# A change to a kernel

A Trainium2 kernel in raw Bass. Each change is traced through the code before it is run; then its result is given, and at the end why.

## The inputs

From the reference program:

~~~python
kernel_name = 'mk_adaln_d2_jaxref_r8_3ee3b4'
~~~

The reference program's inputs, by name, type and shape:

~~~text
L0_attn_x: float32 [1, 2048, 256]
L0_attn_Wq: float32 [256, 256]
L0_attn_bq: float32 [256]
L0_attn_Wk: float32 [256, 256]
L0_attn_bk: float32 [256]
L0_attn_Wv: float32 [256, 256]
L0_attn_bv: float32 [256]
L0_ffn_router_w: float32 [8, 256]
L0_ffn_gate_w: float32 [8, 256, 176]
L0_ffn_up_w: float32 [8, 256, 176]
L0_ffn_down_w: float32 [8, 176, 256]
L0_ffn_s_gate_w: float32 [256, 352]
L0_ffn_s_gate_b: float32 [352]
L0_ffn_s_up_w: float32 [256, 352]
L0_ffn_s_up_b: float32 [352]
L0_ffn_s_down_w: float32 [352, 256]
L0_ffn_s_down_b: float32 [256]
L0_c: float32 [1, 256]
L0_wmod: float32 [256, 1536]
L1_attn_A_l: float32 [32, 32]
L1_attn_r_l: float32 [1]
L1_attn_B_l: float32 [32, 32]
L1_attn_C_l: float32 [32, 32]
L1_ffn_weight: float32 [256, 256]
L1_ffn_bias: float32 [256]
L1_c: float32 [1, 256]
L1_wmod: float32 [256, 1536]
~~~

## The kernel

This version passes the check below. Parts that the changes do not touch are left out, as marked.

~~~python
from contextlib import ExitStack
import concourse.bass as bass
import numpy as np
from concourse import mybir
F32 = mybir.dt.float32
BF16 = mybir.dt.bfloat16
F32R = mybir.dt.float32r
ALU = mybir.AluOpType
ACT = mybir.ActivationFunctionType
AX = mybir.AxisListType
P = 128
T, D = 2048, 256
KT = D // P
NT = T // P
CH = 512
NC = T // CH
TPC = CH // P
H, DH = 16, 16
G = 4
NG = H // G
NU = NC * NG
MT = T // P
# ... lines 23 to 29 left out
GP = G // 2
# ... lines 31 to 33 left out
VW = 32
E, I, SI = 8, 176, 352
# ... lines 36 to 52 left out
TURN_MAX = MT + 1 - LEAD
MI = G * TPC
def build(nc, x_in, wq, bq, wk, bk, wv, bv, routerT, gate_w, up_w, down_w, sg_w, sg_b, su_w, su_b,
# ... lines 56 to 69 left out
    with ctx:
# ... lines 71 to 93 left out
        rec = new("rec", [P, TPC, G])
# ... lines 95 to 101 left out
        q_reg = region(4 * G * CH * 2)
        qp_reg = region(KT * 3 * T * 2)
        p_reg = region(2 * G * CH * 4)
        e_reg = region(8192)
        v_reg = region(MT * H * VW * 4)
        hT = at("hT", [P, KT, T], F32, hT_reg)
        kst = at("kst", [P, HP, T], F32R, k_reg)
        qst = at("qst", [P, 4, GP, CH], F32R, q_reg)
        xh = at("xh", [P, 2, TPC, D], F32, q_reg)
        q32 = at("q32", [P, 2, CH], F32, q_reg + 8192)
        parts = at("parts", [P, SLOTS, 2, CH], F32R, qp_reg)
        prob = at("prob", [P, 2, G, CH], F32, p_reg)
        o_sb = at("o_sb", [P, CH], F32, e_reg)
        o_tm = at("o_tm", [P, TPC, G, VW], F32, e_reg + 2048)
        att_u = at("att_u", [P, TPC, G, DH], F32, e_reg + 4096)
        xt = at("xt", [P, D], F32, e_reg + 5120)
        vp = at("vp", [P, MT, H, VW], F32, v_reg)
# ... lines 119 to 131 left out
        hTc = at("hTc", [P, KT, CH], F32, v_reg + W_B + NI * D * 4)
        hT_hi = at("hT_hi", [P, KT, T], F32R, hT_reg)
        hT_lo = at("hT_lo", [P, NC * KT * CH], F32R, q_reg)
        sig = at("sig", [P, 2, CH], F32, k3)
        hid = at("hid", [P, 2, CH], F32, k3 + 4096)
        hid_hi, hid_lo = at("hid_hi", [P, 2, CH], F32R, k3 + 8192), at("hid_lo", [P, 2, CH], F32R, k3 + 12288)
        xh1 = at("xh1", [P, TPC, D], F32, qp_reg + 14336)
        ceT = at("ceT", [3 * CR, T], BF16, qp_reg + 18432)
        h32 = [at("h32a", [P, CH], F32, qp_reg + 22528), at("h32b", [P, CH], F32, k1 + W_B)]
# ... lines 141 to 171 left out
        ps = ctx.enter_context(nc.psum_tensor("ps", [P, 8, CH], F32))
# ... lines 173 to 191 left out
        sc_ps, p_s, pv_s, o_s, oT_ps, oT_s = sem("sc_ps"), sem("p_s"), sem("pv_s"), sem("o_s"), sem("oT_ps"), sem("oT_s")
# ... lines 193 to 234 left out
        def up_piece(i):
            return slice(P * UP_PIECES[i], P * UP_PIECES[i + 1] if i + 1 < len(UP_PIECES) else IA)
        def half_tiles(h):
            return slice(END + 2 * h, END + 2 * h + 2)
# ... lines 239 to 243 left out
        def _(sp):
# ... lines 245 to 263 left out
            def load_q(g, c):
                for b in range(2):
                    for r in range(BLK):
                        row = HALF * b + DH * r
                        sp.dma_start(qst[row:row + DH, g, :, :].bitcast(F32),
                                     qd[Q_PART[r]].rearrange("(h b d) n -> b d h n", b=2, d=DH)[b][
                                         :, GP * g:GP * (g + 1), bass.ts(c, CH)]).then_inc(q_in, 16)
# ... lines 271 to 281 left out
            def store_items(lo, hi):
                for n in range(lo, hi):
# ... lines 284 to 288 left out
                    sp.dma_start((kd if which == "k" else qd)[:, P * ft:P * (ft + 1), CH * c:CH * (c + 1)]
# ... lines 290 to 311 left out
            for v in range(2, G):
# ... lines 313 to 317 left out
            for v in range(G, NU):
                c, g = v // NG, v % NG
                if v == G:
                    stored(sp, range(len(ITEMS) - SLOTS, len(ITEMS)))
                sp.wait_ge(sc_ps, G * MT * (v - NG + 1))
# ... lines 323 to 325 left out
                store_max((v - 1) % NG)
                sp.wait_ge(nm_in, 16 * MAX_LOADS * v)
                if v == G:
                    load_gate_up(wg_raw, gate_w, sg_w, ffw_in[0])
            sp.wait_ge(nm_s, NU)
            store_max(NG - 1)
            sp.wait_ge(sc_ps, G * MT * (NU - 2))
            load_gate_up(wu_raw, up_w, su_w, ffw_in[1])
            sp.wait_ge(sc_ps, G * MT * (NU - 1))
# ... lines 335 to 339 left out
            sp.wait_ge(pv_s, MT * NU)
# ... lines 341 to 353 left out
        def _(pe):
            def mod_columns(n, wmod_n, bank, cols):
                for j in cols:
# ... lines 357 to 360 left out
            def mod_row(wmod_n, cb_n, j, bank):
                for k in range(KT):
                    last = nc.tensor.matmul(ps[:, bank, :], cb_n[:, k, :], wmod_n[:, k, CH * j:CH * (j + 1)],
# ... lines 364 to 374 left out
            def project(n, ks=range(2)):
# ... lines 376 to 383 left out
                for k in ks:
                    last = nc.tensor.matmul(ps[:, 4 + n % 2, :], w[:, k, P * ft:P * (ft + 1)],
                                            hT[:, k, CH * c:CH * (c + 1)], start=k == 0, stop=k == KT - 1)
# ... lines 387 to 390 left out
                    pe.wait_ge(v_s, i - 1)
                for j in parts:
                    for k in range(KT):
                        last = nc.tensor.matmul(ps[:, 6 + i % 2, D * j:D * (j + 1)],
                                                hT[:, k, P * (2 * i + j):P * (2 * i + j + 1)], wv_sb[:, k, :],
                                                start=k == 0, stop=k == KT - 1)
                if 1 in parts:
                    last.then_inc(v_ps, 1)
            def fill(i, parts=range(2)):
                which, n = FILL[i]
                if which == "v":
                    project_v(n, parts)
                else:
                    project(n, parts)
            pe.wait_ge(consts, 1)
            transposes(0, 0)
            pe.wait_ge(mod_a, 16)
            pe.wait_ge(c_ready, 1)
            mod_columns(0, wmod_sb, 7, range(4))
            transposes(0, 1)
            pe.wait_ge(wqk_in, 32)
            project(0)
            project(1)
            transposes(0, 2)
            for n in range(2, 6):
                project(n)
            transposes(0, 3)
            for n in range(6, EASY):
                project(n)
            pe.wait_ge(mod_in, 32)
            pe.wait_ge(cb_ready, 1)
            pe.wait_ge(hT_s, KT * NC)
            for j in range(3):
                last = mod_row(wmod_sb, cb, j, j)
            last.then_inc(mrow_ps, 1)
            pe.wait_ge(mcol_ready, 1)
            mod_columns(0, wmod_sb, 7, range(6, 10))
            pe.wait_ge(wv_in, 32)
            pe.wait_ge(mcol_ready, 2)
            for i in range(AHEAD):
                fill(i)
            def maxima(g, i, p, n):
                if not isinstance(n, int) or n >= 2:
                    pe.wait_ge(mx_read, n - 1)
                a, j, m = i // (2 * TPC), i // 2 % TPC, 2 * (i % 2) + p
                for b in range(2):
                    rows = slice(HALF * b, HALF * b + KR)
                    last = nc.tensor.matmul(ps[:, 2 * p + b, :], qst[rows, g, a, P * j:P * (j + 1)],
                                            kst[rows, GP * g + a, CH * m:CH * (m + 1)], start=True, stop=True)
                last.then_inc(mx_ps, 1)
            def max_row(v, bank):
                pe.wait_ge(nmx_s, v + 1)
                nc.tensor.transpose(ps[0:MI, bank, 0:P], nmx[:], ident[:]).then_inc(nmT_ps, 1)
            def unit(u, g, ahead, first=False, beside=None, banks=(4, 5, 6)):
                pe.wait_ge(nm_in, (u + 1) * (16 * MAX_LOADS))
                for t in range(MT):
                    run = (t + LEAD < MI and ahead >= 1) or (t + LEAD >= MI and ahead >= 2)
                    nxt = t + LEAD < MI
                    i = (t + LEAD) % MI
                    v, vg = (u + 1, (g + 1) % NG) if nxt else (u + 2, (g + 2) % NG)
                    if run and i == 0:
                        pe.wait_ge(q_in, (u + 3) * (16 * LOADS))
                    pairs = v * (2 * MI) + 2 * i
                    late = t == 4 and not first
                    def score(k):
                        n = G * t + k
                        bank = banks[n % len(banks)]
                        turn_max = k == 2 and t == TURN_MAX and ahead >= 1
                        if n >= len(banks):
                            pe.wait_ge(p_s, u * (G * MT) + n - len(banks) + 1)
                        elif n == 0 and not first:
                            pe.wait_ge(p_s, u * (G * MT))
                        if turn_max:
                            max_row(u + 1, bank)
                            pe.wait_ge(nmT_s, u + 2)
                        rows = slice(HALF * (k % 2), HALF * (k % 2) + KR + NM)
                        nc.tensor.matmul(ps[:, bank, :], kst[rows, GP * g + k // 2, P * t:P * (t + 1)],
                                         qst[rows, g, k // 2, :], start=True, stop=True).then_inc(sc_ps, 1)
                    def next_maxima(p):
                        if run:
# ... lines 471 to 496 stand in the diff
                            pe.wait_ge(mx_read, pairs + 1)
                        for j in range(TPC):
                            last = nc.tensor.transpose(ps[:, 0, P * j:P * (j + 1)], o_sb[:, P * j:P * (j + 1)], ident[:])
# ... lines 500 to 510 stand in the diff
                    fill(f, (p,))
            pe.wait_ge(kst_in[0], 16 * LOADS)
            pe.wait_ge(q_in, 16 * LOADS)
            pe.wait_ge(mrow_read, 1)
            for i in range(MI):
                for p in range(2):
                    maxima(0, i, p, 2 * i + p)
                    fill_beside(i, p)
            pe.wait_ge(mx_read, 2 * MI)
            max_row(0, 2)
            pe.wait_ge(kst_in[1], 16 * LOADS)
            pe.wait_ge(q_in, 16 * LOADS * 2)
            for i in range(LEAD):
                for p in range(2):
                    if i == 0 and p == 1:
                        pe.wait_ge(nmT_s, 1)
                    maxima(1, i, p, 2 * MI + 2 * i + p)
                    fill_beside(MI + i, p)
            pe.wait_ge(vb_s, MT // 2)
            pe.wait_ge(vconst, 1)
            pe.wait_ge(kst_one, 16 * MAX_LOADS)
            pe.wait_ge(q32_s, len(ITEMS) - EASY)
            pe.wait_ge(kst_in[2], 32 * LOADS)
            unit(0, 0, 2, first=True)
            with pe.Fori(0, NC - 1) as c:
                for g in range(1, NG + 1):
                    unit(c * NG + g, g % NG, 2)
            def turn(q, ft, bank):
                pe.wait_ge(xh_s, TPC * (q + 1))
                for j in range(TPC):
                    last = nc.tensor.transpose(ps[:, bank, P * j:P * (j + 1)], xh1[:, j, P * ft:P * (ft + 1)], ident[:])
                last.then_inc(tr_ps, 1)
            def turn1(c, ft):
                if c or ft:
                    pe.wait_ge(h_full_s, KT * c + ft)
                turn(ln(1, c), ft, 1)
            def hT_pair(part, k, c):
                return (hT_hi[:, k, bass.ts(c, CH)], hT_lo[:, bass.ds((c * KT + k) * CH, CH)])[part]
            def logits(c, bank, col):
                pe.wait_ge(h_lo_s, KT * (c + 1))
                pe.wait_ge(rw_s, 2)
                for j in range(TPC):
                    n = 0
                    for k in range(KT):
                        lo_at = (c * KT + k) * CH + P * j
                        for a, b in ((hT_hi[:, k, CH * c + P * j:CH * c + P * (j + 1)], rw_hi),
                                     (hT_hi[:, k, CH * c + P * j:CH * c + P * (j + 1)], rw_lo),
                                     (hT_lo[:, lo_at:lo_at + P], rw_hi)):
                            last = nc.tensor.matmul(ps[:, bank, col + E * j:col + E * (j + 1)], a, b[:, k, :],
                                                    start=n == 0, stop=n == 3 * KT - 1)
                            n += 1
                last.then_inc(lg_ps, 1)
            def turn_combine(c, bank):
                pe.wait_ge(ce_s, c + 1)
                for j in range(TPC):
                    last = nc.tensor.matmul(ps[0:3 * CR, bank, P * j:P * (j + 1)],
                                            ce3[:, j, :, :].rearrange("p a e -> p (a e)"), ident_bf[:], start=True, stop=True)
                last.then_inc(ce_ps, 1)
            def combine_in_bank0(c):
                pe.wait_ge(oT_s, NU - 1)
                if c:
                    pe.wait_ge(ceT_s, c)
                turn_combine(c, 0)
            unit(NU - 3, 1, 2)
            def beside_last_but_one(t):
                if t >= 14:
                    turn1(0, t - 14)
            def beside_last(t):
                if t == 1:
                    logits(0, 2, 0)
                if t in (4, 5):
                    turn1(1, t - 4)
                if t == 5:
                    combine_in_bank0(0)
                if t == 7:
                    logits(1, 2, 32)
                if t in (9, 10):
                    turn1(2, t - 9)
                if t == 10:
                    combine_in_bank0(1)
                if t == 12:
                    logits(2, 2, 64)
            unit(NU - 2, 2, 1, beside=beside_last_but_one)
            unit(NU - 1, 3, 0, beside=beside_last, banks=(4, 5, 6, 3))
            PASSES = ((0, 0), (0, 1), (1, 0))
            def down(n, it, c_read):
                rows = P if it < NI - 1 else LAST
                if c_read is not None:
                    pe.wait_ge(y_read, c_read)
                for part, (a, b) in enumerate(((hid_hi, wd_hi), (hid_hi, wd_lo), (hid_lo, wd_hi))):
                    if part == 0:
                        pe.wait_ge(hid_hi_s, n + 1)
                    if part == 2:
                        pe.wait_ge(hid_lo_s, n + 1)
                    for j in range(TPC):
                        last = nc.tensor.matmul(ps[:, 6 + j // 2, D * (j % 2):D * (j % 2 + 1)],
                                                a[0:rows, it % 2, P * j:P * (j + 1)], b[0:rows, it, :],
                                                start=it == 0 and part == 0 and j % 2 == 0,
                                                stop=it == NI - 1 and part == 2, skip_group_check=True)
                last.then_inc(hid_used, 1)
            def hidden(w, b, c, it):
                rows = P if it < NI - 1 else LAST
                m = 0
                for k in range(KT):
                    for wp, hp in PASSES:
                        last = nc.tensor.matmul(ps[0:rows, b + it % 2, :], w[wp][:, k, P * it:P * it + rows],
                                                hT_pair(hp, k, c), start=m == 0, stop=m == 3 * KT - 1)
                        m += 1
                return last
            pe.wait_ge(wg_s, 2 * KT)
            pe.wait_ge(ceT_s, NC - 2)
# ... lines 622 to 628 stand in the diff
                last = nc.tensor.transpose(ps[:, 5, P * j:P * (j + 1)], o_sb[:, P * j:P * (j + 1)], ident[:])
            last.then_inc(oT_ps, 1)
            def chunk(c, beside, first=False):
                for it in range(NI):
                    n = c * NI + it
                    if not (first and it < 2):
                        pe.wait_ge(t_s, n - 1)
                    if not (first and it < 2):
                        hidden((wg_hi, wg_lo), 0, c, it).then_inc(g_ps, 1)
                    if first and it in UP_PIECES:
                        pe.wait_ge(wu_s, UP_PIECES.index(it) + 1)
                    hidden((wu_hi, wu_lo), 2, c, it).then_inc(u_ps, 1)
                    if it < IE:
                        if first and it == 0:
                            pe.wait_ge(ceT_s, 1)
                            pe.wait_ge(sel_s, 1)
                        else:
                            pe.wait_ge(full_s, c * IE + it)
                        nc.tensor.matmul(ps[:, 4, :], sel[:, P * it:P * (it + 1)], ceT[:, bass.ts(c, CH)],
                                         start=True, stop=True).then_inc(cb_ps, 1)
                    beside(c, it)
                    if first and it == 1:
                        pe.wait_ge(wd_s, 1)
                    if first and it == EARLY + 1:
                        pe.wait_ge(wd2_s, len(DOWN_PIECES))
                    if it >= 1:
                        down(n - 1, it - 1, c if it == 1 and not first else None)
                    elif not first:
                        down(n - 1, NI - 1, None)
            def combine2(c):
                pe.wait_ge(oT_s, NU)
                turn_combine(NC - 2, 5)
            def turn3(c, ft):
                if ft == 0:
                    pe.wait_ge(ceT_s, NC - 1)
                else:
                    pe.wait_ge(h_full_s, KT * (NC - 1) + 1)
                turn(ln(1, NC - 1), ft, 5)
            def logits3(c):
                pe.wait_ge(h_full_s, KT * NC)
                logits(NC - 1, 5, 0)
            def combine3(c):
                pe.wait_ge(lg_s, NC)
                turn_combine(NC - 1, 5)
            def row1(c, j):
                if j == 0:
                    pe.wait_ge(ceT_s, NC)
                    pe.wait_ge(mod1_in, 16)
                    pe.wait_ge(cb_ready, 2)
                else:
                    pe.wait_ge(row_s, j)
                mod_row(wmod1_sb, cb1, j, 5).then_inc(row_ps, 1)
            def beside_first(c, it):
                if it == 2:
                    combine2(c)
                if it in (5, 6):
                    turn3(c, it - 5)
                if it == 7:
                    logits3(c)
                if it == 8:
                    combine3(c)
                if it in (9, 10, 11):
                    row1(c, it - 9)
            chunk(0, beside_first, first=True)
            def l1_turn(c, n, ft):
                d = c - 1
                if n == 2 and ft == 0:
                    if isinstance(c, int) and c == 1:
                        pe.wait_ge(row_s, 3)
                    else:
                        pe.wait_ge(f_read, 2 * d)
                elif ft == 0:
                    pe.wait_ge(za_read, 2 * d + 2)
                    if isinstance(c, int) and c == 1:
                        pe.wait_ge(bwT_s, 1)
                else:
                    pe.wait_ge(hc_s, 4 * d + 2 * (n - 2) + 1)
                turn(ln(n, d), ft, 5)
            def l1_uw(c):
                pe.wait_ge(ux_s, 1)
# ... lines 709 to 717 left out
            def l1_attend(c, half):
                d = c - 1
                if half == 0:
# ... lines 721 to 725 left out
                for i in range(2):
                    j = 2 * half + i
# ... lines 728 to 743 left out
            def l1_feed(c, half):
                d = c - 1
                if half == 0:
# ... lines 747 to 749 left out
                for i in range(2):
                    j = 2 * half + i
# ... lines 752 to 782 left out
            for half in range(2):
                l1_feed(NC - 1, half)
# ... lines 785 to 811 left out
        def _(act):
            act.dma_start(c_col[0][:], c0.rearrange("o (k p) -> p (o k)", p=P), allow_slow_non_contiguous=True).then_inc(c0_in, 16)
            wmod_v = wmod0.rearrange("(k p) n -> p k n", p=P)
            for j in range(3):
                cols = slice(CH * j, CH * (j + 1))
                act.dma_start(wmod_sb[:, :, cols], wmod_v[:, :, cols]).then_inc(mod_in if j else mod_a, 16)
# ... lines 818 to 851 left out
            for f, (which, n) in enumerate(FILL):
                if f == BEFORE:
                    max_rows(0, 2)
                if which == "v":
                    act.wait_ge(v_ps, n + 1)
                    nc.scalar.activation(vp[:, 2 * n:2 * n + 2, :, 0:DH].rearrange("p j h d -> p (j h) d"),
# ... lines 858 to 861 left out
            def leave_output(u):
                act.wait_ge(pv_s, (u + 1) * MT)
# ... lines 864 to 874 left out
            def unit(u, first, ahead, exps={}, banks=(4, 5, 6)):
                for t in range(MT):
                    if t in exps:
                        router_exp(exps[t])
                    if t == 1 and not first:
                        leave_output(u - 1)
                    if t == 4 and not first:
                        leave_transposed(u - 1)
                    for k in range(G):
                        if k == 2 and t == TURN_MAX and ahead >= 1:
                            max_rows(u + 1, banks[(G * t + k) % len(banks)])
                        act.wait_ge(sc_ps, u * (G * MT) + G * t + k + 1)
                        if k == 0 and not (first and t < 2):
                            act.wait_ge(pv_s, u * MT + t - 1)
                        nc.scalar.activation(prob[:, t % 2, k, :], ps[:, banks[(G * t + k) % len(banks)], :], ACT.Exp,
                                             scale=DH ** -0.5).then_inc(p_s, 1)
# ... lines 891 to 903 left out
            def chunk(c, beside, first=False):
                for it in range(NI):
# ... lines 906 to 908 left out
                    if not (first and it < 2):
# ... lines 910 to 916 left out
                    if not (first and it < 2):
# ... lines 918 to 956 left out
            chunk(0, beside_first, first=True)
# ... lines 958 to 969 left out
        def _(dve):
# ... lines 971 to 1019 left out
            def modulate(c):
                for ft in range(KT):
                    dve.wait_ge(tr_ps, KT * c + ft + 1)
                    nc.vector.tensor_scalar(hT[:, ft, CH * c:CH * (c + 1)], ps[:, ft, :], mcol[0][:, 2 + ft:3 + ft],
# ... lines 1024 to 1084 left out
            def unit(u, first, ahead, beside=None):
                for t in range(MT):
# ... lines 1087 to 1096 left out
                    if t == 5 and not first:
# ... lines 1098 to 1111 left out
            def halves(c, ft, bank):
# ... lines 1113 to 1119 left out
                nc.vector.tensor_scalar(hT_hi[:, ft, CH * c:CH * (c + 1)], ps[:, bank, :], scale, shift,
# ... lines 1121 to 1156 left out
            def combine_rows(c, bank):
                dve.wait_ge(ce_ps, c + 1)
                nc.vector.tensor_copy(ceT[:, CH * c:CH * (c + 1)], ps[0:3 * CR, bank, :]).then_inc(ceT_s, 1)
            def begin_feed():
                dve.wait_ge(mcol_ready, 2)
                stored(dve, range(len(ITEMS) - SLOTS, len(ITEMS)))
                dve.wait_ge(att_s, NG * (NC - 1))
# ... lines 1164 to 1186 left out
            def up_rest(i):
                cols = up_piece(i)
                dve.wait_ge(wu_hi_s, i + 1)
                nc.vector.tensor_tensor(wu_lo[:, :, cols], wu_raw[:, :, cols], wu_hi[:, :, cols].bitcast(F32),
# ... lines 1191 to 1196 left out
            def chunk(c, beside, first=False):
                for it in range(NI):
# ... lines 1199 to 1202 left out
                    if not (first and it < 2):
# ... lines 1204 to 1270 left out
            chunk(0, beside_first, first=True)
# ... lines 1272 to 1279 left out
            def add_product(c, half, ready, read, done, row):
                d = c - 1
                dve.wait_ge(ready, 2 * d + half + 1)
                nc.vector.tensor_tensor(yt2[:], ps[:, 5, :].rearrange("p (j d) -> p j d", j=2),
                                        rows1[:, row, :].unsqueeze(1).to_broadcast([P, 2, D]), ALU.mult).then_inc(read, 1)
                dve.wait_ge(read, 2 * d + half + 1)
                xs = x_cols(d * TPC + 2 * half, 2)
                nc.vector.tensor_tensor(xs, xs, yt2[:].rearrange("p j d -> p (j d)"), ALU.add).then_inc(done, 1)
            def attend(c, half):
                dve.wait_ge(res1_s, c)
                if half:
# ... lines 1291 to 1293 left out
                add_product(c, half, za_ps, za_read, za_s, RGA)
# ... lines 1295 to 1324 left out
            def feed(c, half):
                dve.wait_ge(xb_s, c)
                if half:
# ... lines 1328 to 1330 left out
                add_product(c, half, f_ps, f_read, f_s, GB)
# ... lines 1332 to 1406 left out
            for half in range(2):
                feed(NC - 1, half)
# ... lines 1409 to 1429 left out
        def _(pool):
# ... lines 1431 to 1441 left out
            def deviation(n, c):
                q = ln(n, c)
                cols = slice(TPC * c, TPC * (c + 1)) if n == 0 else slice(0, TPC)
                mv, rs = (mv0, rs0) if n == 0 else (mv1, rs1)
                pool.wait_ge(var_s, TPC * (q + 1))
                nc.gpsimd.tensor_scalar(veps[:], mv[:, cols, 1], EPS, None, ALU.add).then_inc(veps_s, 1)
                pool.wait_ge(veps_s, q + 1)
                nc.gpsimd.tensor_tensor(rs[:, cols], veps[:], m05[:], ALU.pow).then_inc(rs_s, 1)
# ... lines 1450 to 1458 left out
            nc.gpsimd.memset(vp[:, :, :, DH + 1:VW], 0.0)
            nc.gpsimd.memset(vp[:, :, :, DH], 1.0).then_inc(vconst, 1)
# ... lines 1461 to 1468 left out
            for f, (which, n) in enumerate(FILL):
                if f == BEFORE:
                    split_max(0)
                if which == "v":
                    pool.wait_ge(v_s, n + 1)
                    v_n = vp[:, 2 * n:2 * n + 2, :, 0:DH]
# ... lines 1475 to 1485 left out
            def add_attention(u, c, g):
                pool.wait_ge(rec_s, u + 1)
                nc.gpsimd.tensor_tensor(att_u[:], o_tm[:, :, :, 0:DH], rec[:].unsqueeze(3).to_broadcast([P, TPC, G, DH]),
                                        ALU.mult).then_inc(att_step, 1)
                pool.wait_ge(att_step, u * 2 + 1)
                w = G * DH
# ... lines 1492 to 1527 left out
            def input_rest(c):
                for ft in range(KT):
                    i = KT * c + ft
                    pool.wait_ge(h_full_s, i + 1)
                    nc.gpsimd.tensor_tensor(hT_lo[:, CH * i:CH * (i + 1)], h32[ft][:],
                                            hT_hi[:, ft, CH * c:CH * (c + 1)].bitcast(F32), ALU.subtract).then_inc(h_lo_s, 1)
            for u in range(NU - 1):
# ... lines 1535 to 1539 left out
                add_attention(u, u // NG, u % NG)
# ... lines 1541 to 1545 left out
                if u == NU - NG:
                    pool.wait_ge(sc_ps, G * MT * (NU - NG + 1))
# ... lines 1548 to 1555 left out
            add_attention(NU - 1, NC - 1, NG - 1)
            pool.wait_ge(att_s, NU)
            pool.wait_ge(pv_s, MT * NU)
# ... lines 1559 to 1564 left out
            pool.wait_ge(sc_ps, G * MT * NU)
# ... lines 1566 to 1601 left out
            def end_deviation(m, h):
                i = 2 * m + h
                cols = slice(2 * h, 2 * h + 2)
                pool.wait_ge(e_var, 2 * (i + 1))
                nc.gpsimd.tensor_scalar(veps[:, cols], mv1[:, cols, 1], EPS, None, ALU.add).then_inc(e_veps, 1)
                pool.wait_ge(e_veps, i + 1)
                nc.gpsimd.tensor_tensor(rs1[:, cols], veps[:, cols], m05[:, cols], ALU.pow).then_inc(e_rs, 1)
# ... lines 1609 to 1649 left out
~~~

## The check

Each version is built for the chip and then run in the instruction-level simulator with its race detector on. The run must end, and the outputs must be finite and agree with the reference within bounds. A version can fail by a data race, a semaphore race, a deadlock, NaN or inf, wrong values, a read of memory that it has not written, or a refusal by the build. The simulator fills memory that was never written with NaN and refuses most reads of bytes that still belong to an earlier tile.

## Change 1, to the kernel above

~~~diff
--- before.py
+++ after.py
@@ -471,26 +471,25 @@
                             if late and p == 0:
                                 pe.wait_ge(oT_s, u)
                             maxima(vg, i, p, pairs + p)
-                    def weigh_before():
+                    def weigh_before(half):
                         if t == 0 and not first:
-                            weigh((g - 1) % NG, MT - 1)
+                            weigh((g - 1) % NG, MT - 1, half)
                         if t >= 1:
-                            if t == 1 and not first:
+                            pe.wait_ge(p_s, u * (G * MT) + G * t)
+                            if t == 1 and half == 0 and not first:
                                 pe.wait_ge(o_s, u)
-                            weigh(g, t - 1)
+                            weigh(g, t - 1, half)
                     score(0)
+                    score(1)
+                    if not late:
+                        next_maxima(0)
+                    score(2)
+                    weigh_before(0)
                     if late:
-                        score(1)
-                        score(2)
                         next_maxima(0)
-                        next_maxima(1)
-                    else:
-                        next_maxima(0)
-                        score(1)
-                        score(2)
-                        next_maxima(1)
                     score(3)
-                    weigh_before()
+                    next_maxima(1)
+                    weigh_before(1)
                     if t == 3 and not first:
                         pe.wait_ge(o_s, u)
                         if ahead >= 1:
@@ -500,11 +499,13 @@
                         last.then_inc(oT_ps, 1)
                     if beside:
                         beside(t)
-            def weigh(g, t):
+            def weigh(g, t, half):
+                cols = slice(CH // 2 * half, CH // 2 * (half + 1))
                 for k in range(G):
-                    last = nc.tensor.matmul(ps[VW * k:VW * (k + 1), 7, :], vp[:, t, G * g + k, :], prob[:, t % 2, k, :],
-                                            start=t == 0, stop=t == MT - 1)
-                last.then_inc(pv_s, 1)
+                    last = nc.tensor.matmul(ps[VW * k:VW * (k + 1), 7, cols], vp[:, t, G * g + k, :], prob[:, t % 2, k, cols],
+                                            start=t == 0 and half == 0, stop=t == MT - 1 and half == 1, skip_group_check=True)
+                if half == 1:
+                    last.then_inc(pv_s, 1)
             def fill_beside(i, p):
                 f = AHEAD + i // 3 * 2 + i % 3
                 if i % 3 < 2 and f < len(FILL):
@@ -622,7 +623,8 @@
             pe.wait_ge(h_full_s, KT * (NC - 1))
             hidden((wg_hi, wg_lo), 0, 0, 0).then_inc(g_ps, 1)
             pe.wait_ge(p_s, NU * G * MT)
-            weigh(NG - 1, MT - 1)
+            for half in range(2):
+                weigh(NG - 1, MT - 1, half)
             hidden((wg_hi, wg_lo), 0, 0, 1).then_inc(g_ps, 1)
             pe.wait_ge(o_s, NU)
             for j in range(TPC):
~~~

### Trace

1. Hunks in order.
- Hunk 1, in `unit`: `weigh_before` takes `half`, and an explicit `p_s` wait is added. The calls become score 0, score 1, `next_maxima(0)` (after score 2 and half 0 when `late`), score 2, half 0, score 3, `next_maxima(1)`, half 1. It touches banks 0 to 6 and 7, `prob`, and semaphores `p_s`, `o_s`, `mx_read`, `oT_s`.
- Hunk 2, `weigh`: the eight-column-group work becomes two halves of 256 columns of bank 7. `start` is only on t=0 half 0, `stop` only on t=15 half 1, `skip_group_check=True`, `pv_s` incremented only at half 1.
- Hunk 3, tail: both halves of the last weigh run after `pe.wait_ge(p_s, NU * G * MT)`.

2. Column slices. CH=512, so half 0 is `0:256` and half 1 is `256:512`. The output is `ps[32k:32k+32, 7, cols]`, and the moving operand is `prob[:, t % 2, k, cols]`, 256 wide. The stationary operand `vp[:, t, 4g+k, :]` is 128x32. Output and moving shapes match. The output start partitions are 0, 32, 64, 96, which are legal column tiles. Together the halves cover all 512 columns once per t.

3. Does half 1 at t=0 accumulate onto the previous unit's sum, since it has `start=False`? The Trainium skill's PSUM page says a `first_mm` matmul clears the bits of the entire 2 KiB bank on the quadrants it writes. Half 0 at t=0, k=0 clears bank 7 on partitions 0-31, for columns 256-511 too. The same holds for k=1, 2, 3 on their own quadrants. Half 1 at t=0 meets clear bits and overwrites. At t=1 both halves find set bits and add. No second `start` appears before t=15, so half 0's sums are not cleared by half 1. The arithmetic equals the old one.

4. Do halves of different groups interleave in bank 7? At unit u, turn 0, half 0 is `weigh((g - 1) % NG, 15, 0)` and half 1 is the same call with 1. Turn 1 begins with `weigh(g, 0, 0)`. Score 3 and the maxima in between write banks 4-6 (3 in the last unit) and 2-3. The order 15/0, 15/1, 0/0, 0/1 is kept, and `skip_group_check=True` covers the columns of half 0 that never receive `stop`. The flag `stop` has no effect on the data; the existing `down` already opens a bank with `start` at `j % 2 == 0` only, with the same flag.

5. Is `prob` complete before half 0, which now runs before score 3? Previously, with three banks, score 3 waited for `u*64 + 4t + 3 - 3 + 1 = u*64 + 4t + 1`. Now half 0 has `pe.wait_ge(p_s, u * (G * MT) + G * t)`.
- t=1, u=0: p_s >= 4, the four exps of t=0.
- t=8: 32, the exps of turns 0 to 7.
- t=15: 60.
With four banks, score 2 alone gives only 4t-1, and the explicit wait supplies the last one.
For turn 0 there is no explicit wait, but `elif n == 0 and not first: pe.wait_ge(p_s, u * (G * MT))` in score 0 covers all exps of unit u-1. The tail has the NU*64 wait.

6. Can ACT overwrite `prob` while half 1 still reads it? ACT at turn t, k=0 waits `pv_s >= u*16 + t - 1`. At t=2 in unit 0 that is 1, reached by the increment on half 1, k=3 of `weigh(g, 0)`. The tensor page says MATMULs complete in program order, so all of both halves is done. At t=0 of unit u it is 16u-1, meaning weigh 14 of unit u-1, which used slot 0. At t=1 it is 16u, meaning weigh 15, slot 1. One increment per t keeps 16 per unit, and the tail brings it to 16*NU, as `sp` and `pool` await.

7. Bank 7 against ACT's copy out. `leave_output(u-1)` waits `pv_s >= 16u`, after both halves of turn 0. The next writer is half 0 at turn 1, guarded by `if t == 1 and half == 0 and not first: pe.wait_ge(o_s, u)`. Half 1 follows in the same queue. For unit 0 bank 7 was last used by `project_v`, and the `vb_s` wait before `unit(0, ...)` is unchanged. After the tail, `pe.wait_ge(o_s, NU)` stays.

8. Does the new order form a cycle? Turn t on the PE:
- Half 0 needs the exps of turn t-1, whose scores were issued last turn. Exp (t-1, 0) needs weigh t-3, issued in turn t-2.
- Score 3 needs exp (t, 0) with three banks, which needs score 0 of t (issued) and pv_s u*16+t-1, weigh t-2, issued in turn t-1.
- Turn 1: half 0 waits `o_s >= u`. ACT's copy stands before its turn-1 exps and needs only pv_s 16u from turn 0.
- Turn 0 half 1 sits behind score 3, needing exp (0,0), which needs 16u-1, already reached in unit u-1.
No cycle appears among PE and ACT.

9. Maxima movement. `maxima` p=0 writes banks 0, 1 and p=1 writes banks 2, 3, with `pe.wait_ge(mx_read, n - 1)` meaning n-2, the same bank pair, has been read. Their mutual order (p=0 then p=1) is unchanged, so that wait still fits. Banks 4-6 are disjoint from them. In the last unit bank 3 serves scores, but `ahead=0` makes `run` false, and the u+1 row of NU-2 was waited through `nmx_s`.

10. Turn 3 and turn 4. The transposes into bank 0 need maxima p=0 of turn 3 read: `pe.wait_ge(mx_read, pairs + 1)`, and p=0 was issued earlier that turn. At turn 4, `late` puts p=0 after half 0, still behind `pe.wait_ge(oT_s, u)`. ACT does `leave_transposed` before its turn-4 exps, while half 0 needs only turn-3 exps, p_s u*64+16. p=1 uses banks 2 and 3 and needs no such wait. It closes.

11. Turn TURN_MAX. `max_row` at score 2 waits for `nmx_s`. Maxima of unit u+1 finish at t = 15-LEAD, two turns earlier, and p=1 of the current turn came after score 2 before the change as well. The DVE reduction code is left out, but relative to score 2 nothing it could need has moved behind it.

12. Score 3 now precedes maxima p=1, so does anyone take `sc_ps` as proof that maxima have finished? `load_q` for v waits `64*(v-3)`, the end of unit v-4, and writes `qst` group v%4. Maxima at turn 15 of that unit read group (v-2)%4 instead. For `sp.wait_ge(sc_ps, G * MT * (NU - 2))`, the pending p=1 reads group 3 of `kst` and `qst`, still needed by unit NU-1. In units NU-2 and NU-1 no maxima run at turn 15. The exact placement of `wu_raw` is left out; it cannot legally cover group 3 at that moment.

13. Weighing. Riskiest are the unstarted half 1 at t=0, closed by bank-wide clearing from half 0 in the same quadrant, and half 0 reading `prob` ahead of score 3, closed by the added `p_s` wait. The maxima reorder is closed by `mx_read` and disjoint banks. A small residue lies in the unseen DVE lines and in the missing `stop` on half 0. The forecast is a pass.

Verdict before the run: it passes the check (chance of passing: 88 in 100).

### Result

The version passed the check. It also gave the right result on a Trainium2 chip.

## Why change 1 passed

A near version failed with a data race:

~~~text
RaceCondition: Single-core race (core 0)
READ(prob_92) without proper synchronization with prior op WRITE(prob_92) which is Activation instruction #1061, but this READ is only synchronized with Activation instructions through #1060.
Prior Instruction I-6767 : ACT Activation wait:S[sc_ps]>=968 out=[dt.float32@prob_92_set+3584:[[4096, 128], [1, 512]]] in=[dt.float32@ps_set+1536:[[4096, 128], [1, 512]], 0, 0.25, 0] func=ActivationFunctionType.Exp  update:S[p_s]++1
[cut]
~~~

From that version to this one:

~~~diff
--- before.py
+++ after.py
@@ -476,4 +476,5 @@
                             weigh((g - 1) % NG, MT - 1, half)
                         if t >= 1:
+                            pe.wait_ge(p_s, u * (G * MT) + G * t)
                             if t == 1 and half == 0 and not first:
                                 pe.wait_ge(o_s, u)
~~~

The easiest place to break is the last unit, `banks=(4, 5, 6, 3)`. Half 0 of the weigh now precedes `score(3)`, so it needs its own proof that turn t-1's four exps are done: `p_s` at u*64+4t. With three banks `score(2)` already waits for exactly that. With four it waits for u*64+4t-1, one exp short. The added `pe.wait_ge(p_s, u * (G * MT) + G * t)` supplies it.

The message fits. `sc_ps` 968 = 15*64+4+3+1 is unit 15, turn 1, k=3. The input offset 1536 is bank 3 and the output offset 3584 is `prob` slot 1, k=3. At turn 2 `score(2)` waits for 967, while that exp brings `p_s` to 968. The reader is likely the k=3 matmul of `weigh(g, 1, 0)`; the message does not name it. Turn 1 was likely spared by `pe.wait_ge(o_s, u)`, since ACT calls `leave_output` after turn 0's exps; its increment is left out. Before change 1, `score(3)` stood before the weigh and waited for u*64+4t.

The split sum holds by the PSUM page: `start` at half 0 clears the whole bank on each quadrant written, so half 1 at t=0 overwrites. The order rule comes from the code and the message.

The trace in hindsight. The forecast was right. Step 5 decided it: four banks leave `score(2)` at 4t-1, and the new wait adds the missing exp. Steps 3 and 6 close the accumulation and the reuse of `prob`.

Step 1 is false in "eight-column-group work": the loop has G = 4 column groups, which become eight matmuls only after the split. Step 4 is false in "write banks 4-6 (3 in the last unit) and 2-3": at turn 4 of a late unit, `next_maxima(0)` also falls between the halves and writes banks 0 and 1; the conclusion stands.

Step 12 inferred the placement of `wu_raw` from left-out lines. The pass, and the right result on the chip, settle the doubts about the DVE lines and the missing `stop` on half 0.

To carry over. When a consumer is moved ahead of an instruction whose semaphore wait protected it, recompute the remaining waits for every bank rotation in use; here three banks still covered the read and four fell one exp short.
